# A change to a kernel

A Trainium2 kernel in raw Bass for eight cores. Each change is traced through the code before it is run; then its result is given, and at the end why.

## The inputs

From the reference program:

~~~python
kernel_name = 'mk_conv_seq_d2_conv_nhwc256_r4_4aea4e'
~~~

The reference program's inputs, by name, type and shape, before any split over the cores:

~~~text
x: float32 [32, 56, 56, 64]
L0_conv_kernel: float32 [3, 3, 64]
L1_conv_afno_w1: float32 [2, 16, 4, 32]
L1_conv_afno_b1: float32 [2, 16, 32]
L1_conv_afno_w2: float32 [2, 16, 32, 4]
L1_conv_afno_b2: float32 [2, 16, 4]
L1_conv_wq: float32 [64, 64]
L1_conv_bq: float32 [64]
L1_conv_wk: float32 [64, 64]
L1_conv_bk: float32 [64]
L1_conv_wv: float32 [64, 64]
L1_conv_bv: float32 [64]
L1_conv_lnk_g: float32 [8, 8]
L1_conv_lnk_b: float32 [8, 8]
L1_conv_lnv_g: float32 [8, 8]
L1_conv_lnv_b: float32 [8, 8]
L1_conv_wo: float32 [64, 64]
L1_conv_bo: float32 [64]
L1_conv_w_up: float32 [512, 64]
L1_conv_b_up: float32 [512]
L1_conv_w_down: float32 [64, 512]
L1_conv_b_down: float32 [64]
L1_conv_n1_g: float32 [64]
L1_conv_n1_b: float32 [64]
L1_conv_n2_g: float32 [64]
L1_conv_n2_b: float32 [64]
L1_conv_n3_g: float32 [64]
L1_conv_n3_b: float32 [64]
~~~

## The kernel

This version passes the check below. Parts that the changes do not touch are left out, as marked.

~~~python
from contextlib import ExitStack
import numpy as np
import concourse.bass as bass
import concourse.mybir as mybir
F32 = mybir.dt.float32
F32R = mybir.dt.float32r
ALU = mybir.AluOpType
ACT = mybir.ActivationFunctionType
AX_X = mybir.AxisListType.X
B, H, W, C = 32, 56, 56, 64
CORES = 8
BC = B // CORES
PAIRS = BC // 2
TOK = H * W
KW = W // 2 + 1
FREQ = KW * H
NB, EXP, HEADS = 16, 8, 8
BS, DH = C // NB, C // HEADS
HID = BS * EXP
RELU_DVE = [(5, 6, 7)] + [(0, 3, 6)] * 7
FF = C * EXP
EPS, LAM = 1e-5, 0.01
P = 128
BANK = 512
T2 = 2 * W
NT = H // 2
CH = 8 * W
NCH = TOK // CH
# ... lines 29 to 37 stand in the diff
KV_AHEAD, KV_LAG = 6, 6
LN1_FROM = NCH - 2
XT_BANKS = (0, 1)
DOWN_BANKS = (7, 6, 7, 6, 7, 1, 0)
# ... lines 42 to 45 left out
NEXT_DVE = NCH - 2
# ... lines 47 to 53 left out
def constants():
    def angle(a, b, n):
        return 2 * np.pi * ((np.outer(a, b)) % n) / n
    k_w, k_h, pos = np.arange(KW), np.arange(H), np.arange(W)
    eye2 = np.eye(2)
    a = angle(pos, k_w, W)
    one = np.stack([np.cos(a), -np.sin(a)], -1) / np.sqrt(W)
    dft_w = np.einsum("ab,wkr->awbkr", eye2, one).reshape(T2, DW)
    a = angle(pos, k_h, H)
    dft_h = np.empty((H, 2, 2, H))
    dft_h[:, 0, 0], dft_h[:, 0, 1] = np.cos(a), -np.sin(a)
    dft_h[:, 1, 0], dft_h[:, 1, 1] = np.sin(a), np.cos(a)
    dft_h = (dft_h / np.sqrt(H)).reshape(2 * H, 2 * H)
    a = angle(k_h, pos, H)
    parts = [np.stack([np.cos(a), np.sin(a)], -1), np.stack([-np.sin(a), np.cos(a)], -1)]
    idft_h = [np.einsum("ab,khr->akbhr", eye2, q / np.sqrt(H)).reshape(2 * H, 4 * H) for q in parts]
    a = angle(k_w, pos, W)
    twice = np.where((k_w == 0) | (k_w == W // 2), 1.0, 2.0)[:, None]
# ... lines 72 to 77 stand in the diff
    def sum_to_first(n):
        rest, first = np.eye(n), np.zeros((n, n))
        rest[0, 1:], rest[0, 0], first[:, 0] = -1, 0, 1
        return rest, first
    head_rest, head_first = (np.kron(np.eye(P // DH), m) for m in sum_to_first(DH))
    image_rest, image_first = (np.kron(np.eye(2), m) for m in sum_to_first(C))
# ... lines 84 to 90 stand in the diff
def laid_out(w):
    f = np.float32
    out = {}
    def pair_col(v):
        return np.tile(np.asarray(v).reshape(C), 2).reshape(P, 1)
    def pair_diag(m):
        z = np.zeros((P, P), f)
        z[:C, :C] = m
        z[C:, C:] = m
        return z
    k = np.asarray(w["L0_conv_kernel"])
# ... lines 102 to 118 stand in the diff
    names = ["n1_g", "n1_b", "n2_g", "n2_b", "n3_g", "n3_b", "bq", "bk", "bv", "bo", "lnv_g", "lnv_b", "b_down"]
    out["w_cols"] = np.concatenate([pair_col(w["L1_conv_" + n]) for n in names], 1)
    for n in ("wq", "wk", "wv", "wo"):
        m = np.asarray(w["L1_conv_" + n])
# ... lines 123 to 126 left out
    for n in ("lnk_g", "lnk_b"):
        out["r_" + n] = np.broadcast_to(np.tile(np.asarray(w["L1_conv_" + n]).reshape(C), 2), (P, P))
    w_up, w_down = np.asarray(w["L1_conv_w_up"]), np.asarray(w["L1_conv_w_down"])
    out["w_up"] = np.tile(w_up.T, (2, 1))
    out["b_up"] = np.asarray(w["L1_conv_b_up"]).reshape(UC, P).T
    out["w_down"] = w_down.T.reshape(UC, P, C).transpose(1, 0, 2).reshape(P, UC * C)
    out["w_n3_b0"] = np.concatenate([np.asarray(w["L1_conv_n3_b"]), np.zeros(C, f)]).reshape(P, 1)
    return {n: np.ascontiguousarray(v, dtype=f) for n, v in out.items()}
# ... lines 135 to 141 stand in the diff
def packed(arrays):
    joined, places = {}, {}
    for group, names in GROUPS.items():
        at, parts = 0, []
        for n in names:
            a = arrays[n]
            parts.append(np.concatenate([a, np.zeros((P - a.shape[0], a.shape[1]), a.dtype)]))
            places[n] = (group, at, a.shape)
            at += a.shape[1]
        joined[group] = np.ascontiguousarray(np.concatenate(parts, 1))
    assert sorted(places) == sorted(arrays)
    return joined, places
def build(nc, x, out, groups, places):
    ctx = ExitStack()
    with ctx:
        def sb(name, shape, dt=F32):
            return ctx.enter_context(nc.sbuf_tensor(name, shape, dt))
        stored = ctx.enter_context(nc.semaphore("stored"))
        sems = []
        def sem(name):
            s = ctx.enter_context(nc.semaphore(name))
            sems.append(s)
            return s
        big = sb("big", [P, 2 * 2 * UC * CH])
        used = groups["prep"].shape[1]
        group_sb = {"first": sb("first_w", list(groups["first"].shape)), "kept": sb("kept_w", list(groups["kept"].shape)),
                    "prep": big[:, 0:used]}
        wt = {n: group_sb[group][0:shape[0], at:at + shape[1]] for n, (group, at, shape) in places.items()}
# ... lines 170 to 176 stand in the diff
        kv_w = sb("kv_w", [P, 2 * P])
        wo_v, wq_g, gc = sb("wo_v", [P, P]), sb("wq_g", [P, P]), sb("gc", [P, P])
        cb0, qb = sb("cb0", [P, 1]), sb("qb", [P, 1])
        y_b = sb("y_b", [P, 1])
        kvb_col = sb("kvb_col", [P, 2])
        up_b = sb("up_b", [P, UC])
        clip_lo, clip_hi = sb("clip_lo", [P, 1]), sb("clip_hi", [P, 1])
        dc_b, dc_s = sb("dc_b", [P, 1]), sb("dc_s", [P, 1])
        xin = sb("xin", [P, TOK])
        x1 = sb("x1", [P, TOK])
        flat = sb("flat", [P, H * ZW])
        zw = flat[:, :].rearrange("p (k h r) -> p k h r", h=H, r=2)
        x3 = flat[:, 0:TOK]
        tk = sb("tk", [P, 2 * KP * P])
# ... lines 191 to 201 stand in the diff
        m_hid = big
        kc = big[:, 0, 0:7, :].rearrange("p a b -> p (a b)")[:, 0:6 * BANK].rearrange(
            "p (n c) -> p n c", c=BANK)
        kv_sq = big[:, 1, 0:5, :].rearrange("p a b -> p (a b)")[:, 0:4 * BANK].rearrange(
            "p (n c) -> p n c", c=BANK)
        vhat = sb("vhat", [P, 3, 2, P])
        khat = sb("khat", [P, 3, 2, P + 2])
        sx = sb("sx", [P, 2 * FREQ])
        spec = sx[:, :].rearrange("p (b f) -> p b f", b=2)
        vw = sx[:, :].rearrange("p (h k r) -> p h k r", h=H, r=2)
        sq = sb("sq", [P, 2, BANK])
        clip = sq
        ln_sum, ln_std, ln_rstd = (sb("ln_" + n, [P, NT * 2]) for n in ("sum", "std", "rstd"))
        kv_sum, kv_std = (sb("kv_" + n, [P, 2, BANK // DH]) for n in ("sum", "std"))
        tap_p = sb("tap_p", [P, (NCH - NEXT_DVE) * CH])
        kv_rstd = sb("kv_rstd", [P, 4, BANK // DH])
        eps = sb("eps", [P, 1])
        kv_masked, kvt = sb("kv_masked", [P, P]), sb("kvt", [P, P])
        t1 = sb("t1", [P, P])
        mix = sb("mix", [P, P])
        ps = ctx.enter_context(nc.psum_tensor("ps", [P, 8, BANK], F32))
        first_in, top_in, low_in, prep_in, kept_in = (
            sem(n) for n in ("first_in", "top_in", "low_in", "prep_in", "kept_in"))
        diag_out, conv_mm, conv_act, tap_out, conv_pool = (
            sem(n) for n in ("diag_out", "conv_mm", "conv_act", "tap_out", "conv_pool"))
        eps_set, w_mm, w_act, w_sel, w_sign, w_fold_mm = (
            sem(n) for n in ("eps_set", "w_mm", "w_act", "w_sel", "w_sign", "w_fold_mm"))
        ones_out = sem("ones_out")
# ... lines 230 to 240 stand in the diff
            sem(n) for n in ("st_mm", "st_act", "st_dve", "ih_mm", "v_out", "vt_mm", "vt_act", "vt_dve", "iw_mm", "x2_out"))
        ln2_mm, ln2_sq, ln2_sum, ln2_std, ln2_rstd, ln2_out, x3_mm, x3_out = (
            sem(n) for n in ("ln2_mm", "ln2_sq", "ln2_sum", "ln2_std", "ln2_rstd", "ln2_out", "x3_mm", "x3_out"))
        kv_mm, kc_out, kv_sqd, kv_summed, kv_stdd, kv_rstdd, k_hat, kv_acc = (
            sem(n) for n in ("kv_mm", "kc_out", "kv_sqd", "kv_summed", "kv_stdd", "kv_rstdd", "k_hat", "kv_acc"))
        kvt_ready, kv_chain, t1_mm, t1_out, mix_mm, mix_ready = (
            sem(n) for n in ("kvt_ready", "kv_chain", "t1_mm", "t1_out", "mix_mm", "mix_ready"))
        x4_mm, ln3_sq, ln3_sum, ln3_std, ln3_rstd, ln3_out = (
            sem(n) for n in ("x4_mm", "ln3_sq", "ln3_sum", "ln3_std", "ln3_rstd", "ln3_out"))
        ut_mm, hi_out, lo_out, up_mm, gelu_out, down_mm, res_out, o_out = (
            sem(n) for n in ("ut_mm", "hi_out", "lo_out", "up_mm", "gelu_out", "down_mm", "res_out", "o_out"))
        all_sems = range(sems[0].num, sems[-1].num + 1)
        assert len(all_sems) == len(sems)
        def bank(b, n, parts=P):
            return ps[0:parts, b, 0:n]
        def quarter(n):
            k, m = QUARTERS[n]
# ... lines 258 to 267 stand in the diff
                eng.wait_ge(v_dve, on_dve)
            else:
                eng.wait_ge(v_pool, t + 1 - on_dve)
        def norm_values(eng, t, done):
            src, by = head_tiles(t, 1)
            eng.tensor_tensor(vhat[0:T2, t % 3, :, :].rearrange("p s (h d) -> p s h d", d=DH)[:, :, :, 1:],
                              src[:, :, :, 1:], by.broadcast_to([T2, 2, P // DH, DH - 1]), ALU.mult)\
               .then_inc(done, 1)
        def head_tiles(t, which):
            src = kc[0:T2, t % 6, :].rearrange("p (s v h d) -> p s v h d", s=2, v=2, d=DH)[:, :, which]
            by = kv_rstd[0:T2, t % 4, :].rearrange("p (s v h) -> p s v h", s=2, v=2)[:, :, which]
            return src, by.unsqueeze(3)
        def st_copy(k):
            rows, o = min(T2, FREQ - k * T2), (k % 2) * 2 * P
            dst = tk_part[0:rows, k, :, :].rearrange("p r (g c) -> p g r c", c=16)
            src = ps[0:rows, ST_BANKS[k // 2], o:o + 2 * P].rearrange("p (g r c) -> p g r c", r=2, c=16)
            return dst, src
        def wait_relu(eng, job):
            step, c = divmod(job, HC)
            on_dve = sum(len(chunks) for chunks in RELU_DVE[:step]) + sum(d <= c for d in RELU_DVE[step])
            if c in RELU_DVE[step]:
                eng.wait_ge(relu_dve, on_dve)
            else:
                eng.wait_ge(relu_act, job + 1 - on_dve)
        def wait_shared(eng, even, odd, job):
            if job % 2 == 0:
                eng.wait_ge(even, job // 2 + 1)
            else:
                eng.wait_ge(odd, job // 2 + 1)
        def tap_area(t, row, n):
# ... lines 298 to 300 left out
            rows = xin[:, :].rearrange("p (h w) -> p h w", w=W)
# ... lines 302 to 305 left out
        def tap_regions(i, row, n):
            (r0, r1, c0, c1), src = tap_area(taps_from(row)[i], row, n)
            to, image = (a[:, :].rearrange("p (h w) -> p h w", w=W)[:, r0:r1, c0:c1] for a in (x1, xin))
# ... lines 309 to 316 left out
        def conv_tap(dve, i, row, n):
            to, before, src = tap_regions(i, row, n)
            dve.scalar_tensor_tensor(to, src, tap_weight(i, row), before, ALU.mult, ALU.add).then_inc(conv_done, 1)
# ... lines 320 to 322 left out
        def deviations(act, first, last, done):
            at = slice(first * 8, last * 8)
            act.activation(ln_std[0:T2, at], ln_sum[0:T2, at], ACT.Sqrt, bias=eps[0:T2, :]).then_inc(done, 1)
# ... lines 326 to 348 left out
        def ln1_squares_sum(dve, g):
            dve.wait_ge(ln1_sq, g + 1)
            dve.tensor_copy(tk[0:T2, g * BANK:(g + 1) * BANK], bank(NEXT_BANKS[g % 2], BANK, T2)).then_inc(ln1_out, 1)
# ... lines 352 to 358 left out
        def row_transform(pe, g):
            pe.wait_ge(x_norm, g + 1)
            if g >= 5:
                pe.wait_ge(dw_out, g - 4)
# ... lines 363 to 365 left out
            mm.then_inc(dw_mm, 1)
        def row_transform_copy(act, g):
            act.wait_ge(dw_mm, g + 1)
            act.activation(zw[:, :, 8 * g:8 * g + 8, :].rearrange("p k h r -> p h k r"),
                           bank(DW_BANKS[g % 5], 4 * DW).rearrange("p (h k r) -> p h k r", h=8, r=2), ACT.Copy,
                           scale=col["n1_g"]).then_inc(dw_out, 1)
        TOP_ROWS = 32
        X_PARTS = ((0, TOP_ROWS, top_in), (TOP_ROWS, H - TOP_ROWS, low_in))
        PE_ROWS = ((0, 8), (8, 4))
        DVE_ROWS = ((12, 16), (28, 12))
        POOL_ROWS = ((40, 8), (48, 8))
# ... lines 377 to 379 left out
        def wait_conv(eng, blk):
            for done, pieces, each in ((conv_act, PE_ROWS, 1), (conv_done, DVE_ROWS, len(TAPS)), (conv_pool, POOL_ROWS, len(TAPS))):
                last = [i for i, (row, n) in enumerate(pieces) if row < 8 * blk + 8 and row + n > 8 * blk]
                if last:
                    eng.wait_ge(done, each * (last[-1] + 1))
        def product_place(job):
            return parts[:, (job % PRODUCTS) * CH:(job % PRODUCTS + 1) * CH]
        with nc.Block() as block:
            @block.sync
            def _(sp):
                sp.dma_start(group_sb["first"][:, :], groups["first"]).then_inc(first_in, 16)
                for row, n, arrived in X_PARTS:
                    at = slice(row * W, (row + n) * W)
                    sp.dma_start(xin[:, at], x[0, :, at]).then_inc(arrived, 16)
                sp.dma_start(group_sb["prep"][:, :], groups["prep"]).then_inc(prep_in, 16)
                sp.dma_start(group_sb["kept"][:, :], groups["kept"]).then_inc(kept_in, 16)
            @block.gpsimd
            def _(pool):
# ... lines 398 to 401 left out
                pool.tensor_tensor(y_b[:, :], col["b_down"], col["n3_b"], ALU.add)
                pool.tensor_scalar(dc_b[:, :], col["n1_b"], float(np.sqrt(W)), None, ALU.mult)
                pool.tensor_scalar(dc_s[:, :], col["n1_b"], float(np.sqrt(TOK)), None, ALU.mult)
                for i, (row, n) in enumerate(POOL_ROWS):
                    for t in range(len(TAPS)):
                        job = i * len(TAPS) + t
                        pool.wait_ge(tap_out, job + 1)
                        if t:
# ... lines 410 to 417 stand in the diff
                pool.tensor_scalar(clip_hi[:, :], wt["b_l2"][:, :], -1.0, LAM, ALU.mult, ALU.add)
                for n in ("r_lnk_g", "r_lnk_b"):
                    pool.tensor_tensor(wt[n][:, :], wt[n][:, :], wt["k_head_mask"][:, :], ALU.mult)
            @block.tensor
            def _(pe):
                def conv_rows(i):
                    row, n = PE_ROWS[i]
                    pe.wait_ge(top_in, 16)
                    o = bank(CONV_BANKS[i], n * W).rearrange("p (h w) -> p h w", w=W)
                    pe.matmul(o, eye[:, :], xin[:, row * W:(row + n) * W].rearrange("p (h w) -> p h w", w=W),
                              start=True, stop=False)
                    for t in range(len(TAPS)):
                        (r0, r1, c0, c1), src = tap_area(t, row, n)
                        mm = pe.matmul(o[:, r0 - row:r1 - row, c0:c1], diag[:, t * P:(t + 1) * P], src,
# ... lines 432 to 442 left out
                def rows_dft(i):
                    pe.wait_ge(x_norm, i + 1)
                    if i >= 2:
                        pe.wait_ge(dw_out, i - 1)
# ... lines 447 to 449 left out
                    mm.then_inc(dw_mm, 1)
# ... lines 451 to 461 left out
                def folded_weights():
# ... lines 463 to 471 left out
                    pe.matmul(ps[:, 2, 0:P], wt["w_wqT"][:, :], rest_g[:, :], start=True, stop=True).then_inc(w_fold_mm, 1)
# ... lines 473 to 491 left out
            def _(act):
# ... lines 493 to 495 left out
                for t in range(len(TAPS)):
                    act.activation(diag[:, t * P:(t + 1) * P], eye[:, :], ACT.Copy, scale=wt["w_conv"][:, t:t + 1])\
                        .then_inc(diag_out, 1)
                def tap_products(i, taps):
                    row, n = POOL_ROWS[i]
                    for t in taps:
# ... lines 502 to 504 left out
                        _, _, src = tap_regions(t, row, n)
                        act.activation(tap_product(t, row, n, product_place(job)), src, ACT.Copy,
                                       scale=tap_weight(t, row)).then_inc(tap_out, 1)
                def conv_copy(i):
                    row, n = PE_ROWS[i]
                    act.wait_ge(conv_mm, i + 1)
                    act.activation(x1[:, row * W:(row + n) * W], bank(CONV_BANKS[i], n * W), ACT.Copy).then_inc(conv_act, 1)
                def square(i):
# ... lines 513 to 515 left out
                    act.activation(sq[0:T2, i % 2, :], bank(LN1_BANKS[i % 4], BANK, T2), ACT.Square, scale=C ** -0.5)\
# ... lines 517 to 519 left out
                    deviations(act, LN1_ORDER[i], LN1_ORDER[i] + 1, ln1_std)
                def spectrum_copy(i):
                    act.wait_ge(dw_mm, i + 1)
                    h = 8 * LN1_ORDER[i]
# ... lines 524 to 539 stand in the diff
                def layer2_sign():
                    act.wait_ge(kept_in, 16)
                    minus = wt["w_l2"][64:128, :].rearrange("p (c o m) -> p c o m", o=2, m=16)[:, :, 0, :]
                    act.activation(minus, minus, ACT.Copy, scale=-1.0)
                def weight_scales():
                    act.wait_ge(prep_in, 16)
                    act.activation(rest_g[:, :], wt["k_image_rest"][:, :], ACT.Copy, scale=col["n2_g"])
                    act.activation(v_fix[:, :], wt["k_head_rest"][:, :], ACT.Copy, scale=col["lnv_g"])
                    act.activation(v_first[:, :], wt["k_head_first"][:, :], ACT.Copy, scale=col["lnv_b"])
                    act.activation(cb0[:, :], col["bo"], ACT.Identity, bias=col["n2_b"]).then_inc(w_act, 1)
                    act.wait_ge(w_act, 1)
                    act.activation(o_sel[:, :], wt["k_image_first"][:, :], ACT.Copy, scale=cb0[:, :])
                def weight_copies():
                    act.wait_ge(w_mm, 1)
                    for n, name in enumerate(("bk", "bv")):
                        act.activation(kvb_col[:, n:n + 1], ps[:, 2, 3 * P + n:3 * P + n + 1], ACT.Identity, bias=col[name])\
                            .then_inc(w_act, 1)
                    act.activation(kv_c[:, :], ps[:, 2, 0:2 * P], ACT.Copy)
                    act.activation(wo_c[:, :], ps[:, 2, 2 * P:3 * P], ACT.Copy)
                    act.wait_ge(w_act, 3)
                    for n, chosen in enumerate((k_sel, v_sel)):
                        act.activation(chosen[:, :], wt["k_image_first"][:, :], ACT.Copy, scale=kvb_col[:, n:n + 1])\
                            .then_inc(w_sel, 1)
                def bias_copies():
                    act.activation(qb[:, :], ps[:, 2, 3 * P + 2:3 * P + 3], ACT.Identity, bias=col["bq"])
                    act.wait_ge(kept_in, 16)
                    for u in range(UC):
                        cp = act.activation(up_b[:, u:u + 1], ps[:, 2, 3 * P + 3 + u:3 * P + 4 + u], ACT.Identity,
                                            bias=wt["b_up"][:, u:u + 1])
                    cp.then_inc(w_sel, 1)
                def folded_copies():
                    act.wait_ge(w_fold_mm, 1)
                    act.activation(kv_w[:, :], ps[:, 3, 0:2 * P], ACT.Copy)
                    act.activation(gc[:, :], ps[:, 3, 2 * P:3 * P], ACT.Copy)
                    act.activation(wo_v[:, :], ps[:, 3, 3 * P:4 * P], ACT.Copy)
                act.wait_ge(low_in, 16)
                tap_products(0, range(len(TAPS)))
# ... lines 577 to 591 stand in the diff
                deviation(2)
                up_high()
                spectrum_copy(0)
# ... lines 595 to 613 left out
            def _(dve):
# ... lines 615 to 622 left out
                def norm(i):
                    blk = LN1_ORDER[i]
# ... lines 625 to 654 left out
                dve.scalar_tensor_tensor(wq_g[:, :], wt["k_image_first"][:, :], qb[:, :], ps[:, 2, 0:P], ALU.mult, ALU.add)
        nc.all_engine_barrier(sems_to_clear=all_sems)
        gk, bk = wt["r_lnk_g"], wt["r_lnk_b"]
        for pair in range(PAIRS):
            final = pair == PAIRS - 1
            with nc.Block() as block:
                @block.sync
# ... lines 662 to 676 stand in the diff
                        sp.dma_start(out[pair, :, at], ostage[:, at]).then_inc(stored, 16)
                @block.tensor
                def _(pe):
                    for g, (first, n) in enumerate(KW_JOBS):
                        for i, k in enumerate(range(first, first + n)):
                            mm = pe.transpose(ps[0:T2, g, i * P:(i + 1) * P], flat[:, k * T2:(k + 1) * T2], eye[:, :])
                        mm.then_inc(zt_mm, 1)
                    for g, (first, n) in enumerate(KW_JOBS):
                        wait_shared(pe, zt_act, zt_dve, g)
                        for i, k in enumerate(range(first, first + n)):
                            mm = pe.matmul(ps[:, g, i * T2:(i + 1) * T2], tk_tile[0:T2, k, :],
                                           wt["k_dft_h"][:, :], start=True, stop=True)
                        mm.then_inc(dh_mm, 1)
# ... lines 690 to 724 stand in the diff
                        if g < 6:
                            job = len(STEPS) * HC - 6 + g
                            wait_relu(pe, job)
                            last = min(max(2 * k + 1 for k in st_pairs(g)), KW - 1)
                            pe.wait_ge(spec_out, max(i + 1 for i, (n, _) in enumerate(STEPS) if QUARTERS[n][0] <= last))
                        else:
                            pe.wait_ge(spec_out, len(STEPS))
                        for k in st_pairs(g):
                            n = min(T2, FREQ - k * T2)
                            for b in range(2):
                                o = ((k % 2) * 2 + b) * P
                                mm = pe.transpose(ps[0:n, ST_BANKS[g], o:o + P], spec[:, b, k * T2:k * T2 + n], eye[:, :])
                        mm.then_inc(st_mm, 1)
                    for step in range(len(STEPS) + 1):
                        if step < len(STEPS):
                            layer1(step)
                        if step == len(STEPS):
# ... lines 742 to 747 left out
                    for g in range(8):
                        wait_shared(pe, st_act, st_dve, g)
                        for k in st_pairs(g):
                            n = min(T2, FREQ - k * T2)
# ... lines 752 to 809 left out
                    pe.matmul(bank(0, P), kvt[:, :], wo_v[:, :], start=True, stop=True).then_inc(t1_mm, 1)
                    pe.wait_ge(t1_out, 1)
                    pe.matmul(bank(1, P), wq_g[:, :], t1[:, :], start=True, stop=True).then_inc(mix_mm, 1)
# ... lines 813 to 842 left out
                    def down(c, u):
# ... lines 844 to 850 left out
                        for b in range(2):
                            mm = pe.matmul(ps[b * C:(b + 1) * C, DOWN_BANKS[c], 0:CH],
                                           wt["w_down"][:, u * C:(u + 1) * C], m_hid[:, c % 2, 2 * u + b, :],
# ... lines 854 to 874 left out
                @block.scalar
                def _(act):
                    for g in range(0, 8, 2):
                        first, n = KW_JOBS[g]
# ... lines 879 to 897 stand in the diff
                            act.wait_ge(l2_mm, step - 1)
                        for c in (c for c in range(HC) if c not in RELU_DVE[step]):
# ... lines 900 to 906 stand in the diff
                            cp = act.activation(*st_copy(k), ACT.Copy)
                        cp.then_inc(st_act, 1)
                    for g in range(0, NT // 4, 2):
                        act.wait_ge(vt_mm, g + 1)
                        act.activation(tk[0:DW, g * BANK:(g + 1) * BANK], bank(g, BANK, DW), ACT.Copy).then_inc(vt_act, 1)
                    def kv_square(t):
# ... lines 913 to 915 left out
                        act.activation(kv_sq[0:T2, t % 4, :], bank(t % 6, BANK, T2), ACT.Square, scale=DH ** -0.5)\
                            .then_inc(kv_sqd, 1)
                    def kv_copy(t):
# ... lines 919 to 921 left out
                        act.activation(kc[0:T2, t % 6, :], bank(t % 6, BANK, T2), ACT.Copy).then_inc(kc_out, 1)
                    def kv_deviation(t):
# ... lines 924 to 926 left out
                        act.activation(kv_std[0:T2, t % 2, :], kv_sum[0:T2, t % 2, :], ACT.Sqrt, bias=eps[0:T2, :])\
                            .then_inc(kv_stdd, 1)
                    for t in range(NT // 4 + 3):
                        if t < NT // 4:
# ... lines 931 to 933 left out
                            act.activation(sq[0:T2, t % 2, :], bank(t, BANK, T2), ACT.Square, scale=C ** -0.5).then_inc(ln2_sq, 1)
# ... lines 935 to 937 left out
                        if t >= 3:
                            g = t - 3
                            act.wait_ge(x3_mm, g + 1)
                            act.activation(x3[:, g * CH:(g + 1) * CH], bank(g, CH), ACT.Copy).then_inc(x3_out, 1)
# ... lines 942 to 952 left out
                    def ln3_square(g):
# ... lines 954 to 956 left out
                        act.activation(sq[0:T2, g % 2, :], bank(g, BANK, T2), ACT.Square, scale=C ** -0.5).then_inc(ln3_sq, 1)
                    def high_parts(c):
# ... lines 959 to 961 left out
                        for b in range(2):
                            rows = slice(b * C, (b + 1) * C)
                            cp = act.activation(u_mov[rows, c % 2, b, :], ps[rows, XT_BANKS[c % 2], 0:CH], ACT.Copy)
                        cp.then_inc(hi_out, 1)
                    def residual(c):
# ... lines 967 to 969 left out
                        act.activation(ostage[:, c * CH:(c + 1) * CH], bank(XT_BANKS[c % 2], CH), ACT.Identity,
                                       bias=y_b[:, :], scale=col["n3_g"]).then_inc(res_out, 1)
# ... lines 972 to 979 left out
                    for c in range(NCH):
                        if c >= 2:
                            act.wait_ge(down_mm, c - 1)
                        for j in range(2 * UC):
                            job = c * 2 * UC + j
                            act.wait_ge(up_mm, job + 1)
                            act.activation(m_hid[:, c % 2, j, :], bank(UP_BANKS[job], CH), ACT.Gelu,
                                           bias=up_b[:, j // 2:j // 2 + 1]).then_inc(gelu_out, 1)
# ... lines 988 to 1000 left out
                def _(dve):
                    for g in range(1, 8, 2):
                        first, n = KW_JOBS[g]
                        dve.wait_ge(zt_mm, g + 1)
                        dve.tensor_copy(tk_tile[0:T2, first:first + n, :],
# ... lines 1006 to 1028 stand in the diff
                        if step < len(STEPS):
                            cols = QUARTERS[STEPS[step][0]][1] * H
                            if step >= 2:
                                dve.wait_ge(l2_mm, step - 1)
# ... lines 1033 to 1040 stand in the diff
                            src = bank(6 + (step - 1) % 2, cols)
                            dve.wait_ge(l2_mm, step)
                            dve.tensor_scalar(clip[:, step % 2, 0:cols], src, clip_lo[:, :], clip_hi[:, :],
                                              ALU.max, ALU.min).then_inc(clip_out, 1)
                            dve.wait_ge(clip_out, step)
                            dve.tensor_tensor(spec[:, b, quarter(n)], src, clip[:, step % 2, 0:cols],
                                              ALU.subtract).then_inc(spec_out, 1)
# ... lines 1048 to 1052 left out
                    dve.wait_ge(zw_ready, 1)
                    for g in range(8):
                        n = min(4, KW - 4 * g)
                        rows = vw[:, :, 4 * g:4 * g + n, :].rearrange("p h k r -> p k h r")
                        dve.wait_ge(ih_mm, g + 1)
                        dve.tensor_tensor(rows, bank(ST_BANKS[g], n * T2).rearrange("p (k h r) -> p k h r", h=H, r=2),
                                          zw[:, 4 * g:4 * g + n, :, :], ALU.add).then_inc(v_out, 1)
                    for g in range(1, NT // 4, 2):
                        dve.wait_ge(vt_mm, g + 1)
                        dve.tensor_copy(tk[0:DW, g * BANK:(g + 1) * BANK], bank(g, BANK, DW)).then_inc(vt_dve, 1)
# ... lines 1063 to 1081 left out
                    for t in range(NT // 4 + 3):
                        if t < NT // 4:
                            at = slice(t * CH, (t + 1) * CH)
                            dve.wait_ge(iw_mm, t + 1)
                            dve.tensor_tensor(x1[:, at], bank(t, CH), x1[:, at], ALU.add).then_inc(x2_out, 1)
# ... lines 1087 to 1110 left out
                    dve.tensor_tensor(kv_masked[:, :], bank(6, P), gk[:, :], ALU.mult).then_inc(kv_chain, 1)
                    dve.wait_ge(kv_chain, 1)
                    dve.scalar_tensor_tensor(kvt[:, :], bk[:, :], ps[:, 6, P:P + 1], kv_masked[:, :],
                                             ALU.mult, ALU.add).then_inc(kvt_ready, 1)
                    dve.wait_ge(t1_mm, 1)
                    dve.tensor_copy(t1[:, :], bank(0, P)).then_inc(t1_out, 1)
                    dve.wait_ge(mix_mm, 1)
                    dve.tensor_tensor(mix[:, :], bank(1, P), gc[:, :], ALU.add).then_inc(mix_ready, 1)
# ... lines 1119 to 1130 left out
                    def low_parts(c):
# ... lines 1132 to 1134 left out
                        for b in range(2):
                            rows, other = slice(b * C, (b + 1) * C), slice((1 - b) * C, (2 - b) * C)
# ... lines 1137 to 1139 left out
                    def output(c):
# ... lines 1141 to 1143 left out
                        dve.tensor_tensor(ostage[:, at], bank(DOWN_BANKS[c], CH), ostage[:, at], ALU.add).then_inc(o_out, 1)
# ... lines 1145 to 1177 left out
                        inverses(dve, 0, NT // 4, ln1_rstd)
                        dve.wait_ge(ln1_rstd, 1)
                        for g in range(NT // 4):
                            ln1_norm(dve, g)
# ... lines 1182 to 1192 stand in the diff
                            .then_inc(ones_out, 1)
                    for t in range(KV_JOBS):
                        pool.wait_ge(kv_rstdd, t + 1)
                        pool.wait_ge(kc_out, t + 1)
                        if t >= 3:
                            pool.wait_ge(kv_acc, t - 2)
                        src, by = head_tiles(t, 0)
                        pool.tensor_tensor(khat[0:T2, t % 3, :, 0:P].rearrange("p s (h d) -> p s h d", d=DH), src,
# ... lines 1201 to 1203 left out
                    if not final:
                        rows = (8 * NEXT_DVE, H - 8 * NEXT_DVE)
                        pool.wait_ge(x_in, 16)
                        pool.wait_ge(ln2_mm, NT // 4)
                        for t in range(len(TAPS)):
                            to, before, src = tap_regions(t, *rows)
                            product = tap_product(t, *rows, tap_p[:, :])
                            if t:
                                pool.wait_ge(conv_pool, t)
                            pool.tensor_scalar(product, src, tap_weight(t, rows[0]), None, ALU.mult).then_inc(tap_out, 1)
                            pool.wait_ge(tap_out, t + 1)
                            pool.tensor_tensor(to, before, product, ALU.add).then_inc(conv_pool, 1)
            nc.all_engine_barrier(sems_to_clear=all_sems)
        with nc.Block() as block:
            @block.sync
            def _(sp):
                sp.wait_ge(stored, 16 * PAIRS * len(STORES))
# ... lines 1221 to 1235 left out
~~~

## The check

Each version is built for the chip and then run in the instruction-level simulator with its race detector on. The run must end, and the outputs must be finite and agree with the reference within bounds. A version can fail by a data race, a semaphore race, a deadlock, NaN or inf, wrong values, a read of memory that it has not written, or a refusal by the build. The simulator fills memory that was never written with NaN and refuses most reads of bytes that still belong to an earlier tile.

## Change 1, to the kernel above

~~~diff
--- before.py
+++ after.py
@@ -29,9 +29,10 @@
 QUARTERS = [(0, 7), (7, 7), (14, 7), (21, 8)]
 KW_JOBS = [j for k, n in QUARTERS for j in ((k, 4), (k + 4, n - 4))]
 assert sum(n for _, n in QUARTERS) == KW
-STEPS = [(0, 0), (0, 1), (1, 0), (2, 0), (3, 0), (1, 1), (2, 1), (3, 1)]
-MOVES = [(0, 1, 1, 4), (0, 2, 3, 8), (1, 1, 3, 8)]
+STEPS = [(n, b) for n in range(len(QUARTERS)) for b in range(2)]
 HC = 2 * NB * HID // P
+ROW_TILES = P // 32
+CHUNK_OF = [2 * (j % ROW_TILES) + j // ROW_TILES for j in range(HC)]
 ST_BANKS = [(len(STEPS) * HC + g) % 6 for g in range(6)] + [6, 7]
 UC = FF // P
 KV_JOBS = NT // 2
@@ -72,6 +73,7 @@
     sin = np.sin(a) * (twice == 2)
     one = np.stack([twice * np.cos(a), -twice * sin], 1) / np.sqrt(W)
     idft_w = np.einsum("ab,krw->akrbw", eye2, one).reshape(DW, T2)
+    sign = np.tile([[1.0], [-1.0]], (C, 1))
     same_image = np.kron(np.eye(2), np.ones((C, C)))
     centre = np.eye(P) - same_image / C
     same_head = np.kron(np.eye(P // DH), np.ones((DH, DH)))
@@ -84,7 +86,7 @@
     out = dict(
         k_dft_w=dft_w, k_dft_h=dft_h, k_idft_re=idft_h[0], k_idft_im=idft_h[1], k_idft_w=idft_w,
         k_centre=centre, k_centre_head=np.eye(P) - same_head / DH,
-        k_head_mask=same_head / TOK, k_eye=np.eye(P),
+        k_head_mask=same_head / TOK, k_eye=np.eye(P), k_sign=sign,
         k_head_rest=head_rest, k_head_first=head_first, k_image_rest=image_rest, k_image_first=image_first,
     )
     return {n: np.ascontiguousarray(v, dtype=np.float32) for n, v in out.items()}
@@ -102,17 +104,17 @@
     out["w_conv"] = np.concatenate([pair_col(k[dy, dx]) for dy, dx in TAPS], 1)
     w1, w2 = np.asarray(w["L1_conv_afno_w1"]), np.asarray(w["L1_conv_afno_w2"])
     b1, b2 = np.asarray(w["L1_conv_afno_b1"]), np.asarray(w["L1_conv_afno_b2"])
-    l1 = np.zeros((2, 2, C // 2, HC, 2, 2, HID), f)
+    l1 = np.zeros((C, 2, 2, 2, 2, HID), f)
     l2 = np.zeros((2, 2, HID, HC, 2, 16), f)
     for n in range(NB):
-        c, blk, half = n // 2, n % 2, n // (NB // 2)
-        rows = slice(n * BS - half * (C // 2), (n + 1) * BS - half * (C // 2))
+        c, blk = n // 2, n % 2
+        rows = slice(n * BS, (n + 1) * BS)
         cols = slice(n * BS - (c // 2) * 16, (n + 1) * BS - (c // 2) * 16)
         for ri in range(2):
             for oi in range(2):
-                l1[:, ri, rows, c, oi, blk] = w1[ri ^ oi, n]
+                l1[rows, ri, c % 2, oi, blk] = w1[ri ^ oi, n]
                 l2[ri, blk, :, c, oi, cols] = w2[ri ^ oi, n]
-    out["w_l1"] = l1.reshape(P, HC * P)
+    out["w_l1"] = l1.reshape(P, 2 * P)
     out["w_l2"] = l2.reshape(P, HC * 32)
     out["b_l1"] = b1.reshape(2, HC, 2, HID).transpose(0, 2, 3, 1).reshape(P, HC)
     out["b_l2"] = b2.reshape(2, 4, 16).transpose(1, 0, 2).reshape(P, 1)
@@ -135,7 +137,7 @@
 GROUPS = {
     "first": ("k_eye", "w_conv", "w_cols", "k_centre", "k_dft_w"),
     "prep": ("k_head_rest", "k_head_first", "k_image_rest", "k_image_first", "k_centre_head", "w_wk", "w_wv", "w_wo",
-             "w_wkT", "w_wvT", "w_wqT", "w_n3_b0", "w_l1", "w_up"),
+             "w_wkT", "w_wvT", "w_wqT", "w_n3_b0", "k_sign", "w_l1", "w_up"),
     "kept": ("k_dft_h", "k_idft_re", "k_idft_im", "k_idft_w", "k_head_mask", "w_l2", "b_l1", "b_l2", "r_lnk_g", "r_lnk_b",
              "b_up", "w_down"),
 }
@@ -170,7 +172,7 @@
         eye = wt["k_eye"]
         v_fix, v_first, wo_c, rest_g, k_sel, v_sel, o_sel = (big[:, used + n * P:used + (n + 1) * P] for n in range(7))
         kv_c, up_g = big[:, used + 7 * P:used + 9 * P], big[:, used + 9 * P:used + 9 * P + FF]
-        l1_hi, l1_lo = sb("l1_hi", [P, HC * P], F32R), sb("l1_lo", [P, HC * P], F32R)
+        l1_w = sb("l1_w", [P, 2 * P])
         up_hi, up_lo = sb("up_hi", [P, FF], F32R), sb("up_lo", [P, FF], F32R)
         col = {n: wt["w_cols"][:, i:i + 1] for i, n in enumerate(
             ["n1_g", "n1_b", "n2_g", "n2_b", "n3_g", "n3_b", "bq", "bk", "bv", "bo", "lnv_g", "lnv_b", "b_down"])}
@@ -191,11 +193,11 @@
         tk_tile = tk[:, :].rearrange("p (t c) -> p t c", c=P)
         tk_part = tk[:, :].rearrange("p (k r c) -> p k r c", k=KP, c=P)
         parts = sb("parts", [P, 4 * FREQ])
-        f_hi, f_lo = (parts[:, n * 2 * FREQ:(n + 1) * 2 * FREQ].bitcast(F32R) for n in range(2))
+        f_sb = parts[:, 0:2 * FREQ]
+        f_mov = parts[:, 2 * FREQ:4 * FREQ].rearrange("p (b f) -> p b f", f=FREQ)
         ostage = sb("ostage", [P, TOK])
         diag = ostage[:, 0:len(TAPS) * P]
-        mov = sb("mov", [P, 4 * FREQ], F32R)
-        f_mov = mov[:, :].rearrange("p (q f) -> p q f", f=FREQ)
+        mov = sb("mov", [P, 4 * CH], F32R)
         u_mov = mov[:, 0:4 * CH].rearrange("p (n b t) -> p n b t", b=2, t=CH)
         big = big[:, :].rearrange("p (n u t) -> p n u t", n=2, t=CH)
         f_hid = big
@@ -230,11 +232,10 @@
         x_in, conv_done = sem("x_in"), sem("conv_done")
         ln1_mm, ln1_out, ln1_sq, ln1_sum, ln1_std, ln1_rstd, x_norm = (
             sem(n) for n in ("ln1_mm", "ln1_out", "ln1_sq", "ln1_sum", "ln1_std", "ln1_rstd", "x_norm"))
-        dw_mm, dw_out, dc_in, zw_ready, zt_mm, zt_act, zt_dve, dh_mm, fh_out, fl_out = (
-            sem(n) for n in ("dw_mm", "dw_out", "dc_in", "zw_ready", "zt_mm", "zt_act", "zt_dve", "dh_mm", "fh_out", "fl_out"))
+        dw_mm, dw_out, dc_in, zw_ready, zt_mm, zt_act, zt_dve, dh_mm, f_act, f_dve = (
+            sem(n) for n in ("dw_mm", "dw_out", "dc_in", "zw_ready", "zt_mm", "zt_act", "zt_dve", "dh_mm", "f_act", "f_dve"))
         v_dve, v_pool = sem("v_dve"), sem("v_pool")
-        fh_moved, fl_moved = ([sem(f"{n}_moved{b}") for b in range(2)] for n in ("fh", "fl"))
-        m_in = [sem(f"m_in{n}") for n in range(len(MOVES))]
+        m_in = [sem(f"m_in{n}") for n in range(len(QUARTERS))]
         l1_mm, relu_act, relu_dve, l2_mm, clip_out, spec_out = (
             sem(n) for n in ("l1_mm", "relu_act", "relu_dve", "l2_mm", "clip_out", "spec_out"))
         st_mm, st_act, st_dve, ih_mm, v_out, vt_mm, vt_act, vt_dve, iw_mm, x2_out = (
@@ -258,10 +259,12 @@
             return slice(k * H, (k + m) * H)
         def st_pairs(g):
             return range(2 * g, min(2 * g + 2, KP))
-        def moved(b, half, part, ri, f, cols):
-            row, ch = part * 64 + ri * 32, b * C + half * 32
-            return (f_mov[row:row + 32, 2 * b + half, cols],
-                    f[ch:ch + 32, ri * FREQ + cols.start:ri * FREQ + cols.stop])
+        def moved(b, ri, cols):
+            return f_mov[ri:P:2, b, cols], f_sb[b * C:(b + 1) * C, ri * FREQ + cols.start:ri * FREQ + cols.stop]
+        def frequencies(g):
+            first, n = KW_JOBS[g]
+            return (f_sb.rearrange("p (r k h) -> p k r h", r=2, h=H)[:, first:first + n],
+                    bank(g, n * T2).rearrange("p (k r h) -> p k r h", r=2, h=H))
         def wait_values(eng, t):
             on_dve = sum(job <= t for job in VALUES_DVE)
             if t in VALUES_DVE:
@@ -410,8 +413,7 @@
                             pool.wait_ge(conv_pool, job)
                         to, before, _ = tap_regions(t, row, n)
                         pool.tensor_tensor(to, before, tap_product(t, row, n, product_place(job)), ALU.add).then_inc(conv_pool, 1)
-                pool.wait_ge(w_sign, 4)
-                pool.tensor_tensor(l1_lo[:, :], wt["w_l1"][:, :], l1_hi[:, :], ALU.subtract)
+                pool.wait_ge(w_sign, 2)
                 pool.tensor_tensor(up_lo[:, :], up_g[:, :], up_hi[:, :], ALU.subtract)
                 pool.wait_ge(kept_in, 16)
                 pool.tensor_scalar(clip_lo[:, :], wt["b_l2"][:, :], -1.0, -LAM, ALU.mult, ALU.add)
@@ -524,16 +526,12 @@
                     act.activation(zw[:, :, h:h + 8, :].rearrange("p k h r -> p h k r"),
                                    bank(ROW_BANKS[i % 2], 4 * DW).rearrange("p (h k r) -> p h k r", h=8, r=2), ACT.Copy,
                                    scale=col["n1_g"]).then_inc(dw_out, 1)
-                def weight_sign(part):
-                    q = (32, 96)[part]
-                    minus = wt["w_l1"][q:q + 32, :].rearrange("p (c o m) -> p c o m", o=2, m=C)[:, :, 0, :]
+                def layer1_sign(oi):
+                    dst, src = (a[:, :].rearrange("p (c o m) -> p c o m", o=2, m=C)[:, :, oi, :] for a in (l1_w, wt["w_l1"]))
                     act.wait_ge(prep_in, 16)
-                    act.activation(minus, minus, ACT.Copy, scale=-1.0).then_inc(w_sign, 1)
+                    act.activation(dst, src, ACT.Copy, scale=1.0 if oi else wt["k_sign"][:, :])
                 def up_scale():
                     act.activation(up_g[:, :], wt["w_up"][:, :], ACT.Copy, scale=col["n3_g"]).then_inc(w_sign, 1)
-                def layer1_high():
-                    act.wait_ge(w_sign, 2)
-                    act.activation(l1_hi[:, :], wt["w_l1"][:, :], ACT.Copy)
                 def up_high():
                     act.wait_ge(w_sign, 3)
                     act.activation(up_hi[:, :], up_g[:, :], ACT.Copy).then_inc(w_sign, 1)
@@ -577,15 +575,14 @@
                 tap_products(1, range(3))
                 conv_copy(0)
                 tap_products(1, range(3, 6))
-                weight_sign(0)
+                layer1_sign(0)
                 conv_copy(1)
-                weight_sign(1)
+                layer1_sign(1)
                 square(0)
                 up_scale()
                 square(1)
                 deviation(0)
                 square(2)
-                layer1_high()
                 deviation(1)
                 tap_products(1, range(6, len(TAPS)))
                 square(3)
@@ -662,15 +659,12 @@
                 def _(sp):
                     if not final:
                         sp.dma_start(xin[:, :], x[pair + 1, :, :]).then_inc(x_in, 16)
-                    for i, (b, first, last, jobs) in enumerate(MOVES):
-                        sp.wait_ge(fh_out, jobs)
-                        sp.wait_ge(fl_out, jobs)
-                        cols = slice(quarter(first).start, quarter(last).stop)
-                        for half in range(2):
-                            for part, f in enumerate((f_hi, f_lo)):
-                                for ri in range(2):
-                                    dst, src = moved(b, half, part, ri, f, cols)
-                                    sp.dma_start(dst.bitcast(F32), src.bitcast(F32)).then_inc(m_in[i], 16)
+                    for n in range(len(QUARTERS)):
+                        sp.wait_ge(f_act, n + 1)
+                        sp.wait_ge(f_dve, n + 1)
+                        for b in range(2):
+                            for ri in range(2):
+                                sp.dma_start(*moved(b, ri, quarter(n))).then_inc(m_in[n], 16)
                     for c, n in STORES:
                         at = slice(c * CH, (c + n) * CH)
                         sp.wait_ge(o_out, c + n)
@@ -690,35 +684,32 @@
                     def layer1(step):
                         n, b = STEPS[step]
                         cols = QUARTERS[n][1] * H
-                        if n == 0:
-                            pe.wait_ge(fh_moved[b], 4)
-                            pe.wait_ge(fl_moved[b], 4)
-                        for i, (image, first, _, _) in enumerate(MOVES):
-                            if (b, n) == (image, first):
-                                pe.wait_ge(m_in[i], 128)
-                        for c in range(HC):
-                            job = step * HC + c
+                        if b == 0:
+                            pe.wait_ge(m_in[n], 64)
+                        for j in range(HC):
+                            job = step * HC + j
                             if job < 6:
-                                pe.wait_ge(fl_out, job + 1)
+                                wait_shared(pe, f_act, f_dve, job)
                             else:
                                 wait_relu(pe, job - 6)
-                            m = f_mov[:, 2 * b + c // 4, quarter(n)]
-                            pe.matmul(bank(job % 6, cols), l1_hi[:, c * P:(c + 1) * P], m, start=True, stop=False)
-                            pe.matmul(bank(job % 6, cols), l1_lo[:, c * P:(c + 1) * P], m, start=False, stop=True)\
-                              .then_inc(l1_mm, 1)
+                            sub, g = divmod(j, ROW_TILES)
+                            rows = slice(32 * g, 32 * g + 32)
+                            pe.matmul(bank(job % 6, cols), l1_w[rows, sub * P:(sub + 1) * P], f_mov[rows, b, quarter(n)],
+                                      start=True, stop=True).then_inc(l1_mm, 1)
                     def layer2(step):
                         cols = QUARTERS[STEPS[step][0]][1] * H
-                        wait_relu(pe, (step + 1) * HC - 1)
-                        wait_relu(pe, (step + 1) * HC - 2)
                         if step < 2:
-                            pe.wait_ge(fl_out, 7 + step)
+                            wait_shared(pe, f_act, f_dve, 6 + step)
                         else:
                             pe.wait_ge(spec_out, step - 1)
                         for odd in range(2):
-                            for q in range(4):
-                                c = 2 * q + odd
+                            for last in (2, 3):
+                                wait_relu(pe, step * HC + odd * ROW_TILES + last)
+                            for q in range(ROW_TILES):
+                                j = odd * ROW_TILES + q
+                                c = CHUNK_OF[j]
                                 mm = pe.matmul(ps[32 * q:32 * q + 32, 6 + step % 2, 0:cols],
-                                               wt["w_l2"][:, c * 32:(c + 1) * 32], f_hid[:, step % 2, c, 0:cols],
+                                               wt["w_l2"][:, c * 32:(c + 1) * 32], f_hid[:, step % 2, j, 0:cols],
                                                start=(odd == 0), stop=(odd == 1))
                         mm.then_inc(l2_mm, 1)
                     def spectrum_transposes(g):
@@ -879,19 +870,11 @@
                         act.wait_ge(zt_mm, g + 1)
                         act.activation(tk_tile[0:T2, first:first + n, :],
                                        bank(g, n * P, T2).rearrange("p (k c) -> p k c", c=P), ACT.Copy).then_inc(zt_act, 1)
-                    for g, (first, n) in enumerate(KW_JOBS):
-                        hi = f_hi[:, :].rearrange("p (r k h) -> p k r h", r=2, h=H)[:, first:first + n]
+                    for g in range(0, 8, 2):
                         act.wait_ge(dh_mm, g + 1)
                         if g == 0:
                             act.wait_ge(dc_in, 1)
-                        act.activation(hi, bank(g, n * T2).rearrange("p (k r h) -> p k r h", r=2, h=H),
-                                       ACT.Copy).then_inc(fh_out, 1)
-                        if g == 1:
-                            act.wait_ge(fh_out, 2)
-                            for half in range(2):
-                                for ri in range(2):
-                                    dst, src = moved(0, half, 0, ri, f_hi, quarter(0))
-                                    act.activation(dst, src, ACT.Copy).then_inc(fh_moved[0], 1)
+                        act.activation(*frequencies(g), ACT.Copy).then_inc(f_act, 1)
                     for step in range(len(STEPS)):
                         cols = QUARTERS[STEPS[step][0]][1] * H
                         if step >= 2:
@@ -900,7 +883,7 @@
                             job = step * HC + c
                             act.wait_ge(l1_mm, job + 1)
                             act.activation(f_hid[:, step % 2, c, 0:cols], bank(job % 6, cols), ACT.Relu,
-                                           bias=wt["b_l1"][:, c:c + 1]).then_inc(relu_act, 1)
+                                           bias=wt["b_l1"][:, CHUNK_OF[c]:CHUNK_OF[c] + 1]).then_inc(relu_act, 1)
                     for g in range(0, 8, 2):
                         act.wait_ge(st_mm, g + 1)
                         for k in st_pairs(g):
@@ -1006,23 +989,9 @@
                                         bank(g, n * P, T2).rearrange("p (k c) -> p k c", c=P)).then_inc(zt_dve, 1)
                     dve.wait_ge(dh_mm, 1)
                     dve.tensor_scalar(ps[:, 0, 0:1], ps[:, 0, 0:1], dc_s[:, :], None, ALU.add).then_inc(dc_in, 1)
-                    for g, (first, n) in enumerate(KW_JOBS):
-                        hi, lo = (f[:, :].rearrange("p (r k h) -> p k r h", r=2, h=H)[:, first:first + n]
-                                  for f in (f_hi, f_lo))
-                        dve.wait_ge(fh_out, g + 1)
-                        dve.tensor_tensor(lo, bank(g, n * T2).rearrange("p (k r h) -> p k r h", r=2, h=H), hi,
-                                          ALU.subtract).then_inc(fl_out, 1)
-                        if g == 1:
-                            dve.wait_ge(fl_out, 2)
-                            for half in range(2):
-                                for ri in range(2):
-                                    dst, src = moved(0, half, 1, ri, f_lo, quarter(0))
-                                    dve.tensor_copy(dst, src).then_inc(fl_moved[0], 1)
-                        if g == 3:
-                            for half in range(2):
-                                for ri in range(2):
-                                    dst, src = moved(1, half, 0, ri, f_hi, quarter(0))
-                                    dve.tensor_copy(dst, src).then_inc(fh_moved[1], 1)
+                    for g in range(1, 8, 2):
+                        dve.wait_ge(dh_mm, g + 1)
+                        dve.tensor_copy(*frequencies(g)).then_inc(f_dve, 1)
                     dve.wait_ge(zt_mm, 1)
                     dve.tensor_scalar(zw[:, 0, :, 0], zw[:, 0, :, 0], dc_b[:, :], None, ALU.add).then_inc(zw_ready, 1)
                     for step in range(len(STEPS) + 1):
@@ -1033,8 +1002,9 @@
                             for c in RELU_DVE[step]:
                                 job = step * HC + c
                                 dve.wait_ge(l1_mm, job + 1)
-                                dve.tensor_scalar(f_hid[:, step % 2, c, 0:cols], bank(job % 6, cols), wt["b_l1"][:, c:c + 1],
-                                                  0.0, ALU.add, ALU.max).then_inc(relu_dve, 1)
+                                dve.tensor_scalar(f_hid[:, step % 2, c, 0:cols], bank(job % 6, cols),
+                                                  wt["b_l1"][:, CHUNK_OF[c]:CHUNK_OF[c] + 1], 0.0, ALU.add, ALU.max)\
+                                   .then_inc(relu_dve, 1)
                         if step >= 1:
                             n, b = STEPS[step - 1]
                             cols = QUARTERS[n][1] * H
@@ -1182,11 +1152,6 @@
                     output(NCH - 1)
                 @block.gpsimd
                 def _(pool):
-                    pool.wait_ge(fl_out, 2)
-                    for half in range(2):
-                        for ri in range(2):
-                            dst, src = moved(1, half, 1, ri, f_lo, quarter(0))
-                            pool.tensor_copy(dst, src).then_inc(fl_moved[1], 1)
                     for t in range(NT // 4):
                         pool.wait_ge(iw_mm, t + 1)
                         pool.memset(tk[0:T2, t * BANK:(t + 1) * BANK].rearrange("p (n c) -> p n c", c=C)[:, :, 0:1], 1.0)\
~~~

### Trace

1. The diff, hunk by hunk.
   - Head: `STEPS` becomes (0,0),(0,1),(1,0)…(3,1). `MOVES` goes, and `ROW_TILES` = 4 and `CHUNK_OF` are new.
   - Constants: a new `k_sign` [128,1], placed in the prep group.
   - `laid_out`: `w_l1` becomes [128, 256] instead of [128, 1024].
   - Buffers: `l1_hi`/`l1_lo` become `l1_w` [128,256] F32. `f_sb` and `f_mov` are the two halves of `parts`. `mov` shrinks to 4*CH.
   - Semaphores: `fh_out`, `fl_out` and the moved ones become `f_act` and `f_dve`. `m_in` has one per quarter.
   - `moved` is rewritten and `frequencies` added.
   - Pool setup: the wait on `w_sign` goes from 4 to 2, and the `l1_lo` subtraction goes.
   - ACT setup: `weight_sign` becomes `layer1_sign`, and `layer1_high` and its call go.
   - SP: four DMAs per quarter.
   - PE: `layer1` uses 32-row tiles, and `layer2` waits and indexes by j.
   - ACT, DVE and Pool in the pair block: spectrum copies alternate, bias columns go through `CHUNK_OF`, and Pool's copies go.

2. `STEPS` and `CHUNK_OF`. HC = 2*16*32/128 = 8. `CHUNK_OF` for j = 0..7 is 0,2,4,6,1,3,5,7, a permutation. In `layer1`, j = 5 gives sub = 1, g = 1, so rows 32..63. Chunk 3 holds blocks 6 and 7, channels 24..31, and with row = 2*ch+ri these are partitions 48..63. They lie inside rows 32..63. The other partitions of that tile, 32..47, belong to chunk 2, whose weights sit in sub 0; the array starts as zeros, so their sub 1 columns are zero. The mapping holds.

3. `w_l1` size: (64,2,2,2,2,32) reshapes to 128 rows by 2*2*2*32 = 256 columns, equal to `2 * P`. `k_sign` is tiled 64 times from [1,-1], giving 128 rows with -1 on odd partitions (ri = 1). The old code negated rows 32..63 and 96..127 in the o = 0 part, which were ri = 1 as well. The new `scale=1.0 if oi else wt["k_sign"][:, :]` negates the same terms. Does `k_sign` exist before it is read? It lies in `prep`, and `layer1_sign` has `act.wait_ge(prep_in, 16)` in front of the activation. Closed.

4. Names and space. `places` must match `arrays`: `k_sign` is in `constants()` and in `GROUPS["prep"]`. The prep group loses 768 columns and gains 1. `big` still has 4*4*448 = 7168 columns. SBUF use shrinks, so no sum is needed. `wt["k_sign"]` is a [P,1] pointer operand, which the Trainium skill on ScalarE lists as a legal scale.

5. Moves. FREQ = 29*56 = 1624, so `parts` has 6496 columns: `f_sb` is 0..3247 and `f_mov` is 3248..6495 as (2,1624). `moved(b, 1, cols)` writes partitions 1,3,…,127, which is 64 rows, from 64 channel rows b*64..b*64+63. The partition step of 2 is in dim 0 of a DMA, not of a compute operand. Four DMAs of 16 give 64 on `m_in[n]`, and `layer1` waits for 64 when b == 0. Closed.

6. The setup semaphore `w_sign`. Could the removed increments leave a count short? The old increments were `weight_sign(0)` 1, `weight_sign(1)` 1, `up_scale` 1 and `up_high` 1, total 4. The old waits were `layer1_high` at 2, `up_high` at 3 and Pool at 4. These agree with exactly those increments.
   In the new code `layer1_sign` ends with `act.activation(dst, src, ACT.Copy, scale=...)` and no `then_inc`. `up_scale` still has `.then_inc(w_sign, 1)`. `up_high` still reads, as context lines of the hunk:
   `act.wait_ge(w_sign, 3)`
   `act.activation(up_hi[:, :], up_g[:, :], ACT.Copy).then_inc(w_sign, 1)`.
   The count reaches 1 after `up_scale`.

7. The ACT order in setup by hand: `layer1_sign(0)`, `conv_copy(1)`, `layer1_sign(1)`, `square(0)`, `up_scale()` (w_sign = 1), `square(1)`, `deviation(0)`, `square(2)`, `deviation(1)`, the tap products, `square(3)`, then `deviation(2)` and `up_high()`. At `up_high` ACT waits for 3. The only other printed increment of `w_sign` is the one attached to the activation behind this very wait. Pool waits for 2, which also needs that increment. Could a left-out line on PE or DVE add two? The old Pool wait of 4 was already met by the four ACT increments, and the new wait of 2 counts `up_scale` plus `up_high`, so the printed numbers leave no room for extra ones. ACT stops with `w_sign` at 1.

8. Consequences. Behind the wait stand `spectrum_copy(0)` and the rest of the ACT setup. Pool never passes `pool.wait_ge(w_sign, 2)`. The block is followed by `nc.all_engine_barrier(sems_to_clear=all_sems)`, which neither engine reaches. No schedule escapes it, since the value depends on no timing.

9. The remaining places, briefly. `layer1`: jobs 0..5 wait on the copy out of bank j through `wait_shared`. Bank job%6 at job 6 waits for relu 0. `layer2` at steps 0 and 1 waits for copies 6 and 7, which read banks 6 and 7. Its relu waits at j = 2,3 and 6,7 cover both engines for `RELU_DVE[0]` = (5,6,7) and (0,3,6): DVE's 0 comes before its 3, and ACT's 1 before its 2. Both operands of `layer1` are F32, start at 0, 32, 64 or 96, and write a bank each. `frequencies(0)` on ACT waits for `dc_in`, and DVE first copies g = 1, in its own bank. Nothing here is a fault, and all of it lies after the barrier.

10. Anything before the stall? `layer1_sign` writes `l1_w` alone and leaves `w_l1` unwritten, so no new race shows in the setup. No new operand gives the build ground to refuse. Forecast: the run stops in the setup block, with ACT at `act.wait_ge(w_sign, 3)` while the count stands at 1, and Pool waiting behind it. This is certain on every schedule.

Verdict before the run: it deadlocks (chance of passing: 2 in 100).

### Result

The version deadlocked.

~~~text
DeadlockException: Deadlock detected!
simulate(): machine quiescent with 47 timeline(s) still parked — deadlock:
  core 0 I-113: parked on SemWait { wait: SyncWait { sync_type: semaphore, id: 115, ant_name: Some("w_sign"), wait_mode: sem_ge_imm, wait_value: Some(2), wait_reg: None }, receive_overhead_ns: 35 }
  core 0 I-198: parked on SemWait { wait: SyncWait { sync_type: semaphore, id: 128, ant_name: Some("dw_out"), wait_mode: sem_ge_imm, wait_value: Some(1), wait_reg: None }, receive_overhead_ns: 29 }
  core 0 I-300: parked on SemWait { wait: SyncWait { sync_type: semaphore, id: 115, ant_name: Some("w_sign"), wait_mode: sem_ge_imm, wait_value: Some(3), wait_reg: None }, receive_overhead_ns: 8 }
[cut]
~~~

## Trying a fix

Steps 6 and 7 found this fault. I-300 is ACT's wait for `w_sign` 3 in `up_high`, and I-113 is Pool's wait for 2. Only `up_scale` counts ahead of ACT, so the repair waits for 1; `up_high` then supplies Pool's second count.

~~~diff
--- before.py
+++ after.py
@@ -534,5 +534,5 @@
                     act.activation(up_g[:, :], wt["w_up"][:, :], ACT.Copy, scale=col["n3_g"]).then_inc(w_sign, 1)
                 def up_high():
-                    act.wait_ge(w_sign, 3)
+                    act.wait_ge(w_sign, 1)
                     act.activation(up_hi[:, :], up_g[:, :], ACT.Copy).then_inc(w_sign, 1)
                 def layer2_sign():
~~~

`up_scale` raises `w_sign` to 1 before `up_high` reads `up_g`, and `up_high` raises it to 2 before Pool reads `up_g` and `up_hi`. No buffer grows. The new `l1_w` needs no count, since PE reads it behind the barrier. What remains is a left-out wait on `w_sign`, a left-out use of `parts`, or a fault in the pair block that the stall hid; the printed waits there hold. Chance of passing: 87 in 100.

The patched version passed the check.

The run confirms that `act.wait_ge(w_sign, 1)` ends the stall and that the pair block passes as printed; the patched version was not run on a chip. The patch cures the fault and gives up no overlap and no part of the change. The forecast's "the printed waits there hold" leans on a left-out line for ACT's relu 4: the place where PE calls `layer2`.

## Why change 1 failed

The rule comes from the code: a wait is never met when the increments that do not themselves stand behind it add up to less than its count. Here they add up to 1, and even with the increment of `up_high` the total is 2, short of 3. Before the change `weight_sign(0)` and `weight_sign(1)` each counted ahead of `up_high`, and with `up_scale` they made its 3. A chip would hang too (not run): the Trainium skill on debugging hangs names an unsatisfiable semaphore wait as a usual cause.

The trace in hindsight. The forecast was right. Step 6 decided it by listing the old increments (1+1+1+1 = 4) and those that remain; step 7 put ACT at `up_high` with the count at 1. Step 7 had to exclude an increment in left-out lines. Its arithmetic made that likely but could not prove it, since a wait for at least 4 is also met by a higher count; the unmet wait for 2 settles the doubt. Step 2's mapping, step 5's moves and step 9's waits in `layer1` and `layer2` lie beyond the stall; the failing run does not test them, but the patched version keeps them and passed. One claim in step 9 is false: for `RELU_DVE[0]` = (5,6,7) the waits of `layer2` at j = 6 and 7 are both on DVE, and those at j = 2 and 3 reach only ACT's relu 3, so they do not cover ACT's relu 4. What covers it is the wait of `layer1(1)` at job 10 for relu 4, provided that `layer1(1)` stands before `layer2(0)` on PE; the line that calls `layer2` is not printed. The slip does not touch the forecast.

To carry over. When a change removes or replaces instructions that carry `then_inc`, recount every wait on that semaphore, on the incrementing engine too, and not only the one wait the diff already lowered.
